# A change to a kernel

A Trainium2 kernel in raw Bass. Each change is traced through the code before it is run; then its result is given, and at the end why.

## The inputs

From the reference program:

~~~python
kernel_name = 'mk_sandwich_d2_jaxref_r8_24cd88'
~~~

The reference program's inputs, by name, type and shape:

~~~text
L0_attn_x: float32 [4, 512, 256]
L0_attn_w_qkv: float32 [6144, 256]
L0_attn_w_o: float32 [256, 2048]
L0_ffn_ln_w: float32 [256]
L0_ffn_ff_ln_w: float32 [256]
L0_ffn_wq: float32 [256, 2048]
L0_ffn_wk: float32 [256, 512]
L0_ffn_wv: float32 [256, 512]
L0_ffn_wo: float32 [2048, 256]
L0_ffn_wg: float32 [256, 16]
L0_ffn_w1: float32 [16, 256, 256]
L0_ffn_w3: float32 [16, 256, 256]
L0_ffn_w2: float32 [16, 256, 256]
L1_attn_ln_q_g: float32 [256]
L1_attn_ln_q_b: float32 [256]
L1_attn_Wq: float32 [256, 256]
L1_attn_bq: float32 [256]
L1_attn_ln_kv_g: float32 [256]
L1_attn_ln_kv_b: float32 [256]
L1_attn_Wkv: float32 [256, 512]
L1_attn_bkv: float32 [512]
L1_attn_ln_h_g: float32 [16]
L1_attn_ln_h_b: float32 [16]
L1_attn_Wo: float32 [256, 256]
L1_attn_bo: float32 [256]
L1_ffn_gate_w: float32 [16, 256]
L1_ffn_w_gate_up: float32 [16, 256, 352]
L1_ffn_w_down: float32 [16, 176, 256]
L1_ffn_shared_gate_up: float32 [256, 704]
L1_ffn_shared_down: float32 [352, 256]
~~~

## The kernel

This version passes the check below. Parts that the changes do not touch are left out, as marked.

~~~python
import numpy as np
from contextlib import ExitStack
import concourse.bass as bass
from concourse import mybir
F32 = mybir.dt.float32
F32R = mybir.dt.float32r
ALU = mybir.AluOpType
ACT = mybir.ActivationFunctionType
AX = mybir.AxisListType
ds = bass.ds
IOA = bass.IndirectOffsetOnAxis
I32 = mybir.dt.int32
U32 = mybir.dt.uint32
P = 128
BATCH, SEQ, DIM = 4, 512, 256
TOKENS = BATCH * SEQ
TILES = TOKENS // P
TB = SEQ // P
KD = DIM // P
# ... lines 20 to 22 left out
A_SCALE = float(1.0 / np.sqrt(A_HD))
NEG = -1e30
EXPERTS, SHARED, TOP_K = 16, 2, 4
M0_HIDDEN, M1_HIDDEN = 256, 176
class Chain:
    def __init__(self, eng, sem):
        self.eng, self.sem, self.n, self.base = eng, sem, 0, 0
# ... lines 30 to 33 left out
    def wait(self, mark=None):
        self.eng.wait_ge(self.sem, self.n + self.base if mark is None else mark)
class Core:
# ... lines 37 to 39 left out
    def sb(self, name, shape, dt=F32):
        return self.ctx.enter_context(self.nc.sbuf_tensor(name, shape, dt))
    def sem(self, name):
        self.sems.append(self.nc.alloc_semaphore(name=name))
        return self.sems[-1]
# ... lines 45 to 48 left out
def attention0(nc, c, w_dram, wo_dram):
    PAIRS = A_HEADS // 2
    U = 2 * BATCH
    with ExitStack() as st:
        def sb(name, shape, dt=F32):
            return st.enter_context(nc.sbuf_tensor(name, shape, dt))
        def pb(name, shape, dt=F32):
            return st.enter_context(nc.psum_tensor(name, shape, dt))
        sem = c.sem
# ... lines 58 to 91 left out
        s_d = sem("a_s_d")
# ... lines 93 to 95 left out
        with nc.Block() as block:
# ... lines 97 to 246 left out
            def _(dve):
# ... lines 248 to 267 left out
                def inverse(i, u):
# ... lines 269 to 271 left out
                    dve.reciprocal(rden[:, slot, :], den[:, slot, :]).then_inc(s_rd, 1)
# ... lines 273 to 317 left out
GROUPS = TILES // TB
def skewed(steps):
    for at in range(GROUPS + max(steps)):
        for level in sorted(steps):
# ... lines 322 to 334 stand in the diff
        sdy, sdx, sdn = sb("sdy", [P, TILES]), sb("sdx", [P, TILES]), sb("sdn", [P, TILES])
        rsy, rsx, rsn = sb("rsy", [P, TILES]), sb("rsx", [P, TILES]), sb("rsn", [P, TILES])
        p_t = [st.enter_context(nc.psum_tensor(f"{name}_pt{i}", [P, SEQ], F32)) for i in range(4)]
        final = out_dram is not None
        has_y = residual and x_dram is None
        has_xn = residual and not final
        split = any(isinstance(o[0], tuple) for o in outs)
        def sems(used, *names):
            return [sem(n) if used else None for n in names]
        s_ld, = sems(x_dram is not None, "loaded")
        s_sum = [sem(f"sum_loaded{g}") for g in range(GROUPS)] if acc else None
        part = sb("part", [P, TILES, DIM]) if acc else None
        s_add, = sems(add is not None, "added")
        s_sty, s_mvy, s_sdy, s_rsy, s_yn, s_x = sems(has_y, "stat_y", "mean_y", "std_y", "rstd_y", "y_norm", "x_sum")
        s_stx, s_mvx, s_sdx, s_rsx, s_xn = sems(has_xn, "stat_x", "mean_x", "std_x", "rstd_x", "x_norm")
        s_scr, s_sdn, s_rsn, s_rows = sems(post is not None, "squares", "std_n", "rstd_n", "rows")
        s_sq, s_stn, s_mvn = sems(post == "ln", "norm_of_x", "stat_n", "mean_n")
        s_tr, s_ht = sems(not final, "transposed", "copied")
        s_hi, = sems(split, "high_part")
        s_out, = sems(final, "stored")
        def tiles(g):
            return range(g * TB, (g + 1) * TB)
        def src_rows(t):
            return rows[:, t // TB, t % TB, :] if post else c.XN[:, t, :]
        with nc.Block() as block:
            @block.sync
            def _(sp):
                if x_dram is not None:
                    for g in range(GROUPS):
                        sp.dma_start(c.X[:, g * TB:(g + 1) * TB, :],
                                     x_dram[g].rearrange("(t p) d -> p t d", p=P)).then_inc(s_ld, 16)
                        sp.wait_ge(s_ld, 16 * (g + 1))
                def rows_of(dram, g):
                    return dram[g * SEQ:(g + 1) * SEQ, 0:DIM].rearrange("(t p) d -> p t d", p=P)
                if acc:
# ... lines 370 to 385 stand in the diff
                        sp.dma_start(out_dram[g].rearrange("(t p) d -> p t d", p=P),
                                     c.X[:, g * TB:(g + 1) * TB, :]).then_inc(s_out, 16)
                    sp.wait_ge(s_out, 16 * GROUPS)
            @block.vector
            def _(dve):
# ... lines 391 to 405 left out
                def inverse(sd, ready, rs, done):
                    def do(g):
                        dve.wait_ge(ready, g + 1)
                        dve.reciprocal(rs[:, g * TB:(g + 1) * TB], sd[:, g * TB:(g + 1) * TB]).then_inc(done, 1)
# ... lines 410 to 418 left out
                def copy_out(g):
# ... lines 420 to 438 left out
                    x.then_inc(s_ht, 1)
# ... lines 440 to 460 left out
                skewed(steps)
            @block.gpsimd
# ... lines 463 to 468 stand in the diff
                    if add == "acc":
                        pool.wait_ge(s_sum[g], 32)
                        pool.tensor_tensor(grp(c.Y, g), grp(c.Y, g), grp(part, g), ALU.add).then_inc(s_add, 1)
                    if add == "xn":
                        pool.tensor_tensor(grp(c.XN, g), grp(c.XN, g), grp(c.Y, g), ALU.add).then_inc(s_add, 1)
                if has_y:
                    for g in range(GROUPS):
                        pool.wait_ge(s_yn, g + 1)
                        pool.tensor_tensor(grp(c.X, g), grp(c.X, g), grp(c.Y, g), ALU.add).then_inc(s_x, 1)
            @block.scalar
            def _(act):
                def root(mv, ready, sd, done):
                    def do(g):
                        act.wait_ge(ready, g + 1)
                        a, b = g * TB, (g + 1) * TB
                        act.activation(sd[:, a:b], mv[:, a:b, 1], ACT.Sqrt, bias=c.eps[:, :]).then_inc(done, 1)
                    return do
                def squares(g):
                    if add == "xn" or residual:
                        act.wait_ge(s_add if add == "xn" else s_xn, g + 1)
                    for t in tiles(g):
                        if t >= 2:
                            act.wait_ge(s_scr, t - 1)
                        act.activation(scratch[:, t % 2, :], c.XN[:, t, :], ACT.Square,
                                       accum_out=mvn[:, t, 0:1] if post == "rms" else c.NORM2[:, t:t + 1]).then_inc(s_scr, 1)
                def rms(g):
                    act.wait_ge(s_scr, TB * (g + 1))
                    a, b = g * TB, (g + 1) * TB
                    act.activation(sdn[:, a:b], mvn[:, a:b, 0], ACT.Sqrt, bias=c.eps[:, :],
                                   scale=1.0 / DIM).then_inc(s_sdn, 1)
# ... lines 499 to 503 left out
                def norm(g):
                    act.wait_ge(s_scr, TB * (g + 1))
                    a, b = g * TB, (g + 1) * TB
                    act.activation(c.NORM[:, a:b], c.NORM2[:, a:b], ACT.Sqrt).then_inc(s_sq, 1)
# ... lines 508 to 522 left out
                if post == "rms":
                    steps[11], steps[12], steps[15] = squares, rms, rms_rows
                if post == "ln":
# ... lines 526 to 531 stand in the diff
                    for g in range(GROUPS):
                        pe.wait_ge(s_rows if post else s_xn, g + 1)
                        if g >= 2:
                            pe.wait_ge(s_ht, g - 1)
                        for k in range(KD):
                            for t in tiles(g):
# ... lines 538 to 543 stand in the diff
B_UNITS = B_PAIRS * B_REP
def attention1(nc, c, w_dram, wo_dram, cos_dram, sin_dram):
    ITEMS = 2 * TB
# ... lines 547 to 549 left out
    RING = 8
    VLAG = CLAG + 1
    TOTAL = B_UNITS * ITEMS
    LOADS = {}
# ... lines 554 to 564 left out
    with ExitStack() as st:
        def sb(name, shape, dt=F32):
            return st.enter_context(nc.sbuf_tensor("b_" + name, shape, dt))
        def pb(name):
            return st.enter_context(nc.psum_tensor("b_" + name, [P, SEQ], F32))
        def sem(name):
            return c.sem("b_" + name)
# ... lines 572 to 807 left out
TOP_K = 4
def moe_dense(nc, c, name, experts, hidden, routed, w13_dram, w2_dram, gate_dram, grouped):
    REST = hidden - P
    packed = REST <= 64
    UP = 64
    WG = 3 * P - (16 if packed else 0) if packed else 4 * P
    PAIRS = experts // 2
    U = 2 * BATCH
    with ExitStack() as st:
        def sb(n, shape, dt=F32):
            return st.enter_context(nc.sbuf_tensor(f"{name}_{n}", shape, dt))
        def pb(n):
            return st.enter_context(nc.psum_tensor(f"{name}_{n}", [P, SEQ], F32))
        def sem(n):
            return c.sem(f"{name}_{n}")
# ... lines 823 to 825 left out
        sg = sb("sg", [P, 2, SEQ])
# ... lines 827 to 829 left out
        gw = sb("gw", [P, KD, routed])
        gw_hi, gw_lo = sb("gw_hi", [P, KD, routed], F32R), sb("gw_lo", [P, KD, routed], F32R)
        lg = sb("lg", [P, TILES, routed])
        ex = sb("ex", [P, TILES, routed])
        wt = sb("wt", [P, TILES, experts])
# ... lines 835 to 837 left out
        top, tsum, tinv = sb("top", [P, TILES]), sb("tsum", [P, TILES]), sb("tinv", [P, TILES])
# ... lines 839 to 844 left out
        s_gw, s_gw1, s_lg, s_lgc = sem("gate_w"), sem("gate_split"), sem("logits"), sem("logits_copied")
        s_dl, s_ex, s_rt = sem("shifted"), sem("exps"), sem("route")
        s_d = sem("dve")
# ... lines 848 to 868 left out
        with nc.Block() as block:
# ... lines 870 to 895 left out
                def logits():
                    pe.wait_ge(s_gw1, 2)
                    for t in range(TILES):
                        if t >= 4:
                            pe.wait_ge(s_lgc, t - 3)
                        rep = DIM // routed
                        parts = [[g[:, k, :].rearrange("p (o n) -> p o n", o=1).to_broadcast([P, rep, routed])
                                  for g in (gw_hi, gw_lo)] for k in range(KD)]
                        hts = [[h[:, k, t * P:(t + 1) * P] for h in (c.HT_hi, c.HT_lo)] for k in range(KD)]
                        out = p_y[t % 4][:, 0:DIM].rearrange("p (o n) -> p o n", o=rep)
                        product(pe, out, list(zip(hts, parts))).then_inc(s_lg, 1)
# ... lines 907 to 1001 left out
            def _(dve):
                chain = Chain(dve, s_d)
                def link(ins):
                    chain.add(ins)
                    chain.wait()
# ... lines 1007 to 1025 left out
                def column(x):
                    return x[:, :].rearrange("p (t o) -> p t o", o=1)
# ... lines 1028 to 1066 left out
                def add_y(i, u):
                    n = i * U + u
                    slot, b = u // BATCH, u % BATCH
                    if b == 0:
                        dve.wait_ge(s_ya, n)
                        e = i * 2 + slot
                        dve.tensor_copy(column_of(slot), wt[:, :, ds(e, 1)]).then_inc(s_we, 1)
# ... lines 1074 to 1087 left out
                def before():
# ... lines 1089 to 1092 left out
                    dve.memset(c.Y[:, :, :], 0.0).then_inc(s_z, 1)
# ... lines 1094 to 1100 left out
NB = (TOKENS * TOP_K + EXPERTS * (P - 1)) // P
NBC = NB + 1
ROWS = TOKENS + P
RCOLS = DIM + EXPERTS
# ... lines 1105 to 1112 stand in the diff
    with ExitStack() as st:
        def sb(n, shape, dt=F32):
            return st.enter_context(nc.sbuf_tensor(f"{name}_{n}", shape, dt))
# ... lines 1116 to 1130 stand in the diff
        CHUNKS = 4
        CHUNK = LISTS // CHUNKS
        l_a, l_b = sb("l_a", [P, 2 * CHUNK, P], F32R), sb("l_b", [P, 2 * CHUNK, NBC], F32R)
        pads, slots = sb("pads", [P, NBC]), sb("slots", [P, NBC], U32)
# ... lines 1135 to 1161 stand in the diff
        s_y, s_ye = sem("down"), sem("y_copied")
        iota = cst[:, 0:P]
        def block_numbers():
            return cst[:, 0:NBC].rearrange("p (o b) -> p o b", o=1).to_broadcast([P, CHUNK, NBC])
        def block_of(i):
            return blk[:, i * CHUNK:(i + 1) * CHUNK].rearrange("p (n o) -> p n o", o=1).to_broadcast([P, CHUNK, NBC])
# ... lines 1168 to 1188 stand in the diff
                    for i, lhs in enumerate((ones, tri)):
                        for r in range(TOP_K):
                            x = pe.matmul(p_cnt[i][:, 0:DIM].rearrange("p (e t) -> p e t", e=EXPERTS), lhs[:, :],
                                          hot[:, :, r, :].rearrange("p t e -> p e t"), start=(r == 0), stop=(r == TOP_K - 1))
                        x.then_inc(s_cnt, 1)
                def lists():
                    for i in range(CHUNKS):
                        pe.wait_ge(s_la, i + 1)
                        pe.wait_ge(s_lb, i + 1)
                        for n in range(i * CHUNK, (i + 1) * CHUNK):
                            at = n % (2 * CHUNK)
# ... lines 1200 to 1210 stand in the diff
                def gate_up(b):
                    if b % 4 == 0 and b < EXPERTS:
                        pe.wait_ge(s_wm[b // 4], 16)
# ... lines 1214 to 1216 left out
                    at = weights_at(b)
# ... lines 1218 to 1222 left out
                def turn_a(b):
# ... lines 1224 to 1227 left out
                    pe.transpose(p_a[b % 2][0:REST, P:2 * P], a[:, b % 2, P:hidden], c.ident[:, :]).then_inc(s_ta, 1)
                def down(b, at):
                    pe.wait_ge(s_at, b + 1)
                    if b >= 2:
                        pe.wait_ge(s_ye, b - 1)
                    for m, rows in enumerate((P, REST)):
# ... lines 1234 to 1240 stand in the diff
                turn_x(0)
                turn_x(1)
                at = {0: gate_up(0)}
                for b in range(NB + 1):
# ... lines 1245 to 1248 left out
                    if b < NB:
                        turn_a(b)
                    if b >= 1:
# ... lines 1252 to 1266 stand in the diff
                    if b >= 2:
                        act.wait_ge(s_h, b - 1)
                    if gain is None:
                        x = act.activation(x_t[:, b % 2, :, :].rearrange("p k n -> p (k n)"), p_x[b % 2][:, 0:DIM], ACT.Copy)
                    else:
                        for k in range(KD):
                            x = act.activation(x_t[:, b % 2, k, :], p_x[b % 2][:, k * P:(k + 1) * P], ACT.Copy,
                                               scale=gain[:, k:k + 1])
                    x.then_inc(s_xt, 1)
                def silu(b):
# ... lines 1277 to 1279 left out
                    act.activation(sg[:, b % 2, :], p_h[b % 2][:, 0:hidden], ACT.Silu).then_inc(s_sg, 1)
                def copy_y(b):
                    act.wait_ge(s_y, b + 1)
                    if b >= 4:
# ... lines 1284 to 1294 stand in the diff
                for b in range(NB + 1):
                    if b + 2 < NB:
                        copy_x(b + 2)
                    if b + 1 < NB:
                        silu(b + 1)
                    if b >= 1:
                        copy_y(b - 1)
# ... lines 1302 to 1328 stand in the diff
            def _(dve):
                chain = Chain(dve, s_d)
                def link(ins):
                    chain.add(ins)
                    chain.wait()
# ... lines 1334 to 1343 stand in the diff
                    shape = [P, TILES, 4, 4]
                    link(dve.tensor_reduce(gmax[:, :, :], grp, AX.X, ALU.max))
                    gt, eq = (cmp[:, i * TILES * 16:(i + 1) * TILES * 16].rearrange("p (t i j) -> p t i j", t=TILES, i=4)
# ... lines 1347 to 1355 left out
                    link(dve.tensor_scalar(grank[:, :, :], grank[:, :, :], 2.0, None, ALU.is_lt))
                    kept = grank[:, :, :].rearrange("p t (g o) -> p t g o", o=1).to_broadcast([P, TILES, 4, n])
                    link(dve.tensor_tensor(grp, grp, kept, ALU.mult))
# ... lines 1359 to 1365 stand in the diff
                    link(dve.tensor_copy(idxf[:, :, :], idx8[:, :, 0:TOP_K]))
                    full = [P, LISTS, EXPERTS]
                    dve.wait_ge(s_cst, 16)
                    numbers = cst[:, 0:EXPERTS].rearrange("p (o e) -> p o e", o=1).to_broadcast(full)
                    chosen = idxf[:, :, :].rearrange("p t (r o) -> p (t r) o", o=1).to_broadcast(full)
                    dve.tensor_tensor(hot[:, :, :, :].rearrange("p t r e -> p (t r) e"), numbers, chosen,
# ... lines 1372 to 1389 stand in the diff
                    link(dve.tensor_tensor_scan(incl[:, :, :].rearrange("p e t -> p (e t)"), seg, p_cnt[0][:, 0:DIM], 0.0,
                                                ALU.mult, ALU.add))
                    more = cmp[:, 0:EXPERTS * 15].rearrange("p (e j) -> p e j", e=EXPERTS)
                    shape = [P, EXPERTS, 15]
                    link(dve.tensor_tensor(more, incl[:, :, TILES - 1:TILES].to_broadcast(shape),
                                           cst[:, M_THR:M_THR + 15].rearrange("p (o j) -> p o j", o=1).to_broadcast(shape), ALU.is_gt))
# ... lines 1396 to 1419 stand in the diff
                    shape = [P, CHUNK, P]
                    dve.tensor_tensor(l_a[:, (i % 2) * CHUNK:(i % 2 + 1) * CHUNK, :],
                                      iota.rearrange("p (o n) -> p o n", o=1).to_broadcast(shape),
# ... lines 1423 to 1431 stand in the diff
                    dve.scalar_tensor_tensor(slots[:, :], p_ix[:, 0:NBC], -1.0, pads[:, :], ALU.add, ALU.add).then_inc(s_slot, 1)
                def block_tables():
                    shape = [P, NBC, EXPERTS]
# ... lines 1435 to 1437 left out
                    link(dve.tensor_reduce(ebp[:, :], view, AX.X, ALU.add))
                    dve.tensor_scalar(w_off[:, :], ebp[:, :], float(WC), float(-WC), ALU.mult, ALU.add).then_inc(s_tab, 1)
# ... lines 1440 to 1447 stand in the diff
                    dve.wait_ge(s_g, b + 1)
                    if b >= 2:
                        dve.wait_ge(s_ta, b - 1)
                    dve.scalar_tensor_tensor(a[:, b % 2, :], sg[:, b % 2, :], gcol[:, b % 4:b % 4 + 1],
                                             p_h[b % 2][:, hidden:HC], ALU.mult, ALU.mult).then_inc(s_a, 1)
                def copy_a(b):
# ... lines 1454 to 1457 left out
                        x = dve.tensor_copy(a_t[:, b % 2, :, :].rearrange("p m n -> p (m n)"), p_a[b % 2][:, 0:2 * P])
                    else:
# ... lines 1460 to 1478 stand in the diff
                gate_column(0)
                for b in range(NB):
                    if b + 1 < NB:
# ... lines 1482 to 1484 left out
C_HEADS, C_HD = 16, 16
C_SLOT = 64
C_PAIRS = C_HEADS // 2
def attention2(nc, c, wq_dram, wkv_dram, wo_dram, bias_dram, bo_dram, gain_dram, cos_dram, sin_dram):
# ... lines 1489 to 1500 left out
    with ExitStack() as st:
        def sb(name, shape, dt=F32):
            return st.enter_context(nc.sbuf_tensor("c_" + name, shape, dt))
        def sem(name):
            return c.sem("c_" + name)
        first = st.enter_context(nc.psum_tensor("c_first", [P, 4, SEQ], F32))
        bank = [first[:, i, :] for i in range(4)]
        bank += [st.enter_context(nc.psum_tensor(f"c_bank{i}", [P, SEQ], F32)) for i in range(4, 8)]
        wq, wkv, wo = sb("wq", [P, KD, DIM]), sb("wkv", [P, KD, W2]), sb("wo", [P, KD, DIM])
        bias, bo = sb("bias", [P, 3 * DIM]), sb("bo", [P, DIM])
        gain = sb("gain", [P, 2, C_HD])
# ... lines 1512 to 1529 left out
        s_w, s_z, s_g, s_h = sem("weights"), sem("zeros"), sem("gains"), sem("h_copied")
        s_p, s_z0, s_scaled = sem("times_gain"), sem("first_zeros"), sem("scaled")
        s_tab, s_proj, s_qk, s_ab, s_r, s_sum = (sem(n) for n in ("tables", "proj", "qk", "products", "rotated", "sum"))
        s_cen, s_sq, s_ssq, s_std, s_rs = (sem(n) for n in ("centred", "square", "square_sum", "std", "rstd"))
# ... lines 1534 to 1537 left out
        s_s2, s_ex, s_pv, s_oe = sem("scores_t"), sem("exp"), sem("pv"), sem("o_copied")
# ... lines 1539 to 1672 left out
                    def square(t):
                        n = b * TB + t
                        act.wait_ge(s_cen, n + 1)
                        act.wait_ge(s_ssq, n)
                        act.activation(sq[:, :], qk[:, t, :], ACT.Square).then_inc(s_sq, 1)
# ... lines 1678 to 1882 left out
def sandwich(nc, x, a_w, a_wo, b_w, b_wo, b_cos, b_sin, m0_w, m0_gate, c_wq, c_wkv, c_wo, c_bias, c_bo, c_gain,
             c_cos, c_sin, m1_w13, m1_w2, m1_gate, ident, a_cos, a_sin, a_mask, b_mask, b_rows, before, scales, m_const, zeros,
             out):
    with ExitStack() as st:
        c = Core(nc, st)
        rows0 = nc.dram_tensor("rows0", (ROWS, RCOLS), F32).ap()
        acc0 = [nc.dram_tensor(f"acc0_{i}", (ROWS, DIM), F32).ap() for i in range(2)]
        c.s_zero, c.zeroed = nc.alloc_semaphore(name="scratch_zeroed"), 3
        c.X, c.XN, c.Y = (c.sb(n, [P, TILES, DIM]) for n in ("X", "XN", "Y"))
        c.ident, c.eps = c.sb("ident", [P, P]), c.sb("eps", [P, 1])
        c.NORM, c.NORM2 = c.sb("norm", [P, TILES]), c.sb("norm_squared", [P, TILES])
        c.scales = c.sb("scales", [P, 6, KD])
        ln_w, ff_ln_w, q_g, q_b, kv_g, kv_b = (c.scales[:, i, :] for i in range(6))
# ... lines 1896 to 1909 left out
        with ExitStack() as raw:
            c.HT = raw.enter_context(nc.sbuf_tensor("HT", [P, KD, TOKENS], F32))
# ... lines 1912 to 1928 left out
        with ExitStack() as split:
            c.HT = split.enter_context(nc.sbuf_tensor("HT0", [P, KD, TOKENS], F32))
            wc = KD * 2 * M0_HIDDEN + 2 * DIM
            c.WM = split.enter_context(nc.sbuf_tensor("WM0", [P, EXPERTS * wc], F32))
# ... lines 1933 to 1945 stand in the diff
            norm_stage(nc, c, "n3", add="acc", acc=acc0, post="ln", outs=((c.HTq, q_g, q_b), (c.HTkv, kv_g, kv_b)))
            attention2(nc, c, c_wq, c_wkv, c_wo, c_bias, c_bo, c_gain, c_cos, c_sin)
            c.free_semaphores()
        with ExitStack() as split:
            c.HT_hi, c.HT_lo = (split.enter_context(nc.sbuf_tensor(n, [P, KD, TOKENS], F32R)) for n in ("HT1_hi", "HT1_lo"))
            norm_stage(nc, c, "n4", outs=(((c.HT_hi, c.HT_lo), None, None),))
            c.before = split.enter_context(nc.sbuf_tensor("before1", [P, EXPERTS, EXPERTS], F32))
# ... lines 1953 to 1960 left out
def tables():
    f = np.float32
    pos = np.arange(SEQ, dtype=f)
# ... lines 1964 to 1982 left out
    m_const = np.zeros((P, M_COLS), f)
# ... lines 1984 to 1990 left out
    before = (expert[None, :] < expert[:, None]).astype(f)[None]
# ... lines 1992 to 2022 left out
    gate = np.concatenate([gu[:, :, :n], np.stack([sgu[:, :n], sgu[:, n:2 * n]])])
# ... lines 2024 to 2051 left out
~~~

## The check

Each version is built for the chip and then run in the instruction-level simulator with its race detector on. The run must end, and the outputs must be finite and agree with the reference within bounds. A version can fail by a data race, a semaphore race, a deadlock, NaN or inf, wrong values, a read of memory that it has not written, or a refusal by the build. The simulator fills memory that was never written with NaN and refuses most reads of bytes that still belong to an earlier tile.

## Change 1, to the kernel above

~~~diff
--- before.py
+++ after.py
@@ -322,13 +322,14 @@
             if 0 <= at - level < GROUPS:
                 steps[level](at - level)
 def norm_stage(nc, c, name, x_dram=None, add=None, residual=True, post=None, outs=(), out_dram=None,
-               fetch=None, store=None, keep=None, acc=None):
+               fetch=None, store=None, keep=None, acc=None, gate=None,
+               rows_in=None):
     with ExitStack() as st:
         def sb(n, shape, dt=F32):
             return st.enter_context(nc.sbuf_tensor(f"{name}_{n}", shape, dt))
         def sem(n):
             return c.sem(f"{name}_{n}")
-        rows = sb("rows", [P, GROUPS, TB, DIM]) if post else None
+        rows = (rows_in if rows_in is not None else sb("rows", [P, GROUPS, TB, DIM])) if post else None
         scratch = sb("scratch", [P, 2, DIM])
         sty, stx, stn = sb("sty", [P, TILES, 6]), sb("stx", [P, TILES, 6]), sb("stn", [P, TILES, 6])
         mvy, mvx, mvn = sb("mvy", [P, TILES, 2]), sb("mvx", [P, TILES, 2]), sb("mvn", [P, TILES, 2])
@@ -370,16 +371,16 @@
                     for g in range(GROUPS):
                         for dst, src in zip((c.Y, part), acc):
                             sp.dma_start(dst[:, g * TB:(g + 1) * TB, :], rows_of(src, g)).then_inc(s_sum[g], 16)
+                if gate is not None:
+                    sp.dma_start(c.gw[:, :, :], gate).then_inc(c.s_gw, 16)
                 if keep is not None:
                     for g in range(GROUPS):
                         sp.dma_start(rows_of(keep, g), c.XN[:, g * TB:(g + 1) * TB, :]).then_inc(c.s_kept, 16)
                 if store is not None:
                     for g in range(GROUPS):
-                        fetch(sp, g)
                         sp.wait_ge(s_rows if post else s_xn, g + 1)
                         src = rows[:, g, :, :] if post else c.XN[:, g * TB:(g + 1) * TB, :]
                         sp.dma_start(rows_of(store, g), src).then_inc(c.s_stored, 16)
-                    sp.wait_ge(c.s_stored, 16 * GROUPS)
                 if final:
                     for g in range(GROUPS):
                         sp.wait_ge(s_x, g + 1)
@@ -463,6 +464,9 @@
             def _(pool):
                 def grp(b, g):
                     return b[:, g * TB:(g + 1) * TB, :]
+                if fetch is not None:
+                    for g in range(GROUPS):
+                        fetch(pool, g)
                 for g in range(GROUPS):
                     if add == "y":
                         pool.tensor_tensor(grp(c.Y, g), grp(c.Y, g), grp(c.XN, g), ALU.add).then_inc(s_add, 1)
@@ -526,6 +530,15 @@
                     steps[11], steps[12] = squares, norm
                     steps[13] = root(mvn, s_mvn, sdn, s_sdn)
                 skewed(steps)
+            def logits(pe, g):
+                if g == 0:
+                    pe.wait_ge(c.s_gw, 16)
+                pe.wait_ge(s_ht, g + 1)
+                for t in tiles(g):
+                    for k in range(KD):
+                        x = pe.matmul(c.p_lg[:, t * EXPERTS:(t + 1) * EXPERTS], c.HT[:, k, t * P:(t + 1) * P], c.gw[:, k, :],
+                                      start=(k == 0), stop=(k == 1))
+                x.then_inc(c.s_lg, 1)
             if not final:
                 @block.tensor
                 def _(pe):
@@ -538,6 +551,10 @@
                                 x = pe.transpose(p_t[2 * (g % 2) + k][:, (t % TB) * P:(t % TB + 1) * P],
                                                  src_rows(t)[:, k * P:(k + 1) * P], c.ident[:, :])
                         x.then_inc(s_tr, 1)
+                        if gate is not None and g >= 1:
+                            logits(pe, g - 1)
+                    if gate is not None:
+                        logits(pe, GROUPS - 1)
 B_HEADS, B_KV, B_HD = 32, 8, 64
 B_PAIRS = B_KV // 2
 B_REP = B_HEADS // B_KV
@@ -1105,8 +1122,7 @@
 LISTS = TILES * TOP_K
 M_TRI, M_SEG, M_THR, M_TOK, M_DUMP = P, 2 * P, 4 * P, 4 * P + 16, 5 * P - 96
 M_COLS = M_DUMP + 1
-def moe(nc, c, name, hidden, shared, gate_dram, const_dram, before_dram, rows_dram, acc_dram, w_of, s_wm, shared_dram, gain,
-        grouped):
+def moe(nc, c, name, hidden, const_dram, rows_dram, acc_dram, s_wm, gain, grouped):
     HC = 2 * hidden
     WC = KD * HC + 2 * DIM
     REST = hidden - P
@@ -1116,15 +1132,15 @@
         def sem(n):
             return c.sem(f"{name}_{n}")
         wm = c.WM
-        gw = sb("gw", [P, KD, EXPERTS])
         cst = sb("cst", [P, M_COLS])
+        RING = 8
         tri, ones = sb("tri", [P, P], F32R), sb("ones", [P, P], F32R)
         lg, ex, wt = sb("lg", [P, TILES, EXPERTS]), sb("ex", [P, TILES, EXPERTS]), sb("wt", [P, TILES, EXPERTS])
         top8, idx8 = sb("top8", [P, TILES, 8]), sb("idx8", [P, TILES, 8], U32)
         idxf = sb("idxf", [P, TILES, TOP_K])
         hot = sb("hot", [P, TILES, TOP_K, EXPERTS], F32R)
         tsum, tinv = sb("tsum", [P, TILES]), sb("tinv", [P, TILES])
-        incl, pos = sb("incl", [P, EXPERTS, TILES]), sb("pos", [P, EXPERTS, TILES])
+        incl, pos = sb("incl", [P, EXPERTS, TILES]), sb("pos", [P, TILES, EXPERTS])
         nbx, inb, base, base_p = (sb(n, [P, EXPERTS]) for n in ("nbx", "inb", "base", "base_p"))
         posr, blk, off = (sb(n, [P, LISTS]) for n in ("posr", "blk", "off"))
         posi, blki, offi = (sb(n, [P, LISTS], I32) for n in ("posi", "blki", "offi"))
@@ -1135,27 +1151,33 @@
         ebp, w_off = sb("ebp", [P, NBC]), sb("w_off", [P, NBC], I32)
         gmax, grank = sb("gmax", [P, TILES, 4]), sb("grank", [P, TILES, 4])
         plain = c.Y[:, :, :].rearrange("p t d -> p (t d)")
+        two = plain[:, 12 * DIM:14 * DIM].rearrange("p (t r e) -> p t r e", t=TILES, r=2)
+        l_d = plain[:, 0:2 * CHUNK * NBC].rearrange("p (s n b) -> p s n b", s=2, n=CHUNK)
         x_t = plain[:, 0:2 * DIM].rearrange("p (s k n) -> p s k n", s=2, k=KD)
         sg, a = (plain[:, i * DIM:i * DIM + 2 * hidden].rearrange("p (s n) -> p s n", s=2) for i in (2, 4))
         a_t = plain[:, 6 * DIM:8 * DIM].rearrange("p (s m n) -> p s m n", s=2, m=2)
         ys = plain[:, 8 * DIM:12 * DIM].rearrange("p (s n) -> p s n", s=4)
+        less = sb("less", [P, TILES])
+        s_less = sem("less")
         gsel, gcol = sb("gsel", [P, 4, EXPERTS]), sb("gcol", [P, 4])
         spare = c.XN[:, :, :].rearrange("p t d -> p (t d)")
-        cmp = spare[:, 0:NBC * EXPERTS]
+        cmp = spare[:, TILES * DIM - NBC * EXPERTS:TILES * DIM]
         l_r = spare[:, 0:2 * CHUNK * NBC].rearrange("p (s n b) -> p s n b", s=2, n=CHUNK)
-        hot_b = spare[:, NBC * EXPERTS:2 * NBC * EXPERTS].rearrange("p (b e) -> p b e", b=NBC)
-        xg = spare[:, 2 * NBC * EXPERTS:2 * NBC * EXPERTS + 4 * RCOLS].rearrange("p (s n) -> p s n", s=4)
-        bank = [st.enter_context(nc.psum_tensor(f"{name}_p{i}", [P, SEQ], F32)) for i in range(8)]
+        hot_b = spare[:, 0:NBC * EXPERTS].rearrange("p (b e) -> p b e", b=NBC)
+        xg = spare[:, NBC * EXPERTS:NBC * EXPERTS + RING * RCOLS].rearrange("p (s n) -> p s n", s=RING)
+        EARLY = (TILES * DIM - 2 * NBC * EXPERTS) // RCOLS
+        bank = [c.p_lg] + [st.enter_context(nc.psum_tensor(f"{name}_p{i}", [P, SEQ], F32)) for i in range(1, 8)]
         p_x, p_h, p_a, p_y = bank[0:2], bank[2:4], bank[4:6], bank[6:8]
-        p_lg, p_cnt, p_ix = bank[0:2], bank[2:4], bank[4]
-        s_cst, s_gw, s_gain = sem("constants"), sem("gate_w"), sem("gates_stored")
-        s_one, s_lg = sem("ones"), sem("logits")
+        p_cnt, p_ix = bank[2:4], bank[4]
+        s_cst, s_gain, s_one, s_top = sem("constants"), sem("gates_stored"), sem("ones"), sem("largest")
+        s_sum = sem("gate_sums")
         s_dl, s_ex, s_wt = sem("shifted"), sem("exps"), sem("gates")
         s_hot, s_cnt = sem("one_hot"), sem("counts")
-        s_la, s_lr, s_lb = (sem(n) for n in ("list_a", "list_raw", "list_b"))
+        s_pos, s_la, s_lr, s_ld, s_lb = (sem(n) for n in ("positions", "list_a", "list_raw", "list_distance", "list_b"))
+        s_sq = sem("list_square")
         s_ix, s_slot, s_tab = sem("slot_part"), sem("slots"), sem("tables")
         s_d = sem("dve")
-        s_xg = [sem(f"gathered{i}") for i in range(4)]
+        s_xg = [sem(f"gathered{i}") for i in range(RING)]
         s_acc = [sem(f"summed{i}") for i in range(2)]
         s_tx, s_xt, s_h, s_sg = sem("x_transposed"), sem("x_copied"), sem("gate_up"), sem("silu")
         s_g, s_a, s_ta, s_at = sem("gate_column"), sem("act_product"), sem("a_transposed"), sem("a_copied")
@@ -1168,21 +1190,12 @@
         with nc.Block() as block:
             @block.sync
             def _(sp):
-                sp.dma_start(gw[:, :, :], gate_dram).then_inc(s_gw, 16)
                 sp.dma_start(cst[:, :], const_dram).then_inc(s_cst, 16)
-                sp.wait_ge(s_wt, 1)
+                sp.wait_ge(s_wt, 3)
                 sp.dma_start(rows_dram[0:TOKENS, DIM:RCOLS].rearrange("(t p) e -> p t e", p=P), wt[:, :, :]).then_inc(s_gain, 16)
                 sp.wait_ge(s_gain, 16)
             @block.tensor
             def _(pe):
-                def logits():
-                    pe.wait_ge(s_gw, 16)
-                    for t in range(TILES):
-                        for k in range(KD):
-                            x = pe.matmul(p_lg[t // 8][:, (t % 8) * EXPERTS:(t % 8 + 1) * EXPERTS],
-                                          c.HT[:, k, t * P:(t + 1) * P], gw[:, k, :], start=(k == 0), stop=(k == 1))
-                        if t % 8 == 7:
-                            x.then_inc(s_lg, 1)
                 def counts():
                     pe.wait_ge(s_one, 2)
                     pe.wait_ge(s_hot, 1)
@@ -1200,11 +1213,11 @@
                             x = pe.matmul(p_ix[:, 0:NBC], l_a[:, at, :], l_b[:, at, :], start=(n == 0), stop=(n == LISTS - 1))
                         x.then_inc(s_ix, 1)
                 def turn_x(b):
-                    pe.wait_ge(s_xg[b % 4], 16 * (b // 4 + 1))
+                    pe.wait_ge(s_xg[b % RING], 16 * (b // RING + 1))
                     if b >= 2:
                         pe.wait_ge(s_xt, b - 1)
                     for k in range(KD):
-                        x = pe.transpose(p_x[b % 2][:, k * P:(k + 1) * P], xg[:, b % 4, k * P:(k + 1) * P], c.ident[:, :])
+                        x = pe.transpose(p_x[b % 2][:, k * P:(k + 1) * P], xg[:, b % RING, k * P:(k + 1) * P], c.ident[:, :])
                     x.then_inc(s_tx, 1)
                 def weights_at(b):
                     return pe.value_load(w_off[0:1, b:b + 1], min_val=0, max_val=(EXPERTS - 1) * WC)
@@ -1234,7 +1247,6 @@
                         x = pe.matmul(p_y[b % 2][:, 0:DIM], a_t[0:rows, b % 2, m, :],
                                       wm[0:rows, ds(at + (KD * HC + m * DIM), DIM)], start=(m == 0), stop=(m == 1))
                     x.then_inc(s_y, 1)
-                logits()
                 counts()
                 lists()
                 pe.wait_ge(s_tab, 1)
@@ -1252,15 +1264,26 @@
                         down(b - 1, at.pop(b - 1))
             @block.scalar
             def _(act):
+                def tokens_of(i, q):
+                    t = i * (CHUNK // TOP_K) + q
+                    return cst[:, M_TOK + t:M_TOK + t + 1]
+                def part_b(i, q):
+                    at = (i % 2) * CHUNK + q * TOP_K
+                    return l_b[:, at:at + TOP_K, :]
                 def list_b(i):
                     act.wait_ge(s_lr, i + 1)
-                    if i >= 2:
-                        act.wait_ge(s_ix, i - 1)
                     for q in range(CHUNK // TOP_K):
-                        t = i * (CHUNK // TOP_K) + q
-                        at = (i % 2) * CHUNK + q * TOP_K
-                        x = act.activation(l_b[:, at:at + TOP_K, :], l_r[:, i % 2, q * TOP_K:(q + 1) * TOP_K, :], ACT.Copy,
-                                           scale=cst[:, M_TOK + t:M_TOK + t + 1])
+                        x = act.activation(part_b(i, q), l_r[:, i, q * TOP_K:(q + 1) * TOP_K, :], ACT.Copy, scale=tokens_of(i, q))
+                    x.then_inc(s_lb, 1)
+                def square(i):
+                    act.wait_ge(s_ld, i + 1)
+                    act.activation(l_d[:, i, :, :], l_d[:, i, :, :], ACT.Square).then_inc(s_sq, 1)
+                def list_b_of_square(i):
+                    act.wait_ge(s_sq, i + 1)
+                    act.wait_ge(s_ix, i + 1)
+                    for q in range(CHUNK // TOP_K):
+                        x = act.activation(part_b(CHUNKS // 2 + i, q), l_d[:, i, q * TOP_K:(q + 1) * TOP_K, :], ACT.Relu,
+                                           bias=tokens_of(CHUNKS // 2 + i, q), scale=less[:, 4 * (2 + i) + q:4 * (2 + i) + q + 1])
                     x.then_inc(s_lb, 1)
                 def copy_x(b):
                     act.wait_ge(s_tx, b + 1)
@@ -1284,11 +1307,18 @@
                         act.wait_ge(s_acc[b % 2], 16 * (b // 2 - 1))
                     act.activation(ys[:, b % 4, :], p_y[b % 2][:, 0:DIM], ACT.Copy).then_inc(s_ye, 1)
                 act.wait_ge(s_cst, 16)
+                act.activation(ones[:, :], cst[:, M_SEG + 1:M_SEG + 2].to_broadcast([P, P]), ACT.Copy).then_inc(s_one, 1)
                 act.activation(tri[:, :], cst[:, M_TRI:M_TRI + P], ACT.Copy).then_inc(s_one, 1)
                 act.wait_ge(s_dl, 1)
                 act.activation(ex[:, :, :], ex[:, :, :], ACT.Exp).then_inc(s_ex, 1)
-                for i in range(CHUNKS):
-                    list_b(i)
+                act.activation(less[:, :], cst[:, M_TOK:M_TOK + TILES], ACT.Copy, scale=-1.0).then_inc(s_less, 1)
+                act.wait_ge(s_less, 1)
+                list_b(0)
+                square(0)
+                list_b(1)
+                square(1)
+                list_b_of_square(0)
+                list_b_of_square(1)
                 copy_x(0)
                 copy_x(1)
                 silu(0)
@@ -1302,27 +1332,44 @@
             @block.gpsimd
             def _(pool):
                 def gather(b):
-                    if b >= 4:
-                        pool.wait_ge(s_tx, b - 3)
-                        pool.wait_ge(s_g, b - 3)
-                    pool.indirect_dma_start(out=xg[:, b % 4, :], out_offset=None, in_=rows_dram[:, :],
-                                            in_offset=IOA(ap=slots[:, b:b + 1], axis=0)).then_inc(s_xg[b % 4], 16)
+                    pool.indirect_dma_start(out=xg[:, b % RING, :], out_offset=None, in_=rows_dram[:, :],
+                                            in_offset=IOA(ap=slots[:, b:b + 1], axis=0)).then_inc(s_xg[b % RING], 16)
                 def add_rows(b):
                     pool.wait_ge(s_ye, b + 1)
                     if b >= 2:
                         pool.wait_ge(s_acc[b % 2], 16 * (b // 2))
                     pool.indirect_dma_start(out=acc_dram[b % 2][:, :], out_offset=IOA(ap=slots[:, b:b + 1], axis=0),
                                             in_=ys[:, b % 4, :], in_offset=None, compute_op=ALU.add).then_inc(s_acc[b % 2], 16)
+                full = [P, TILES, EXPERTS]
+                pool.wait_ge(s_top, 1)
+                pool.tensor_tensor(ex[:, :, :], lg[:, :, :], top8[:, :, 0:1].to_broadcast(full), ALU.subtract).then_inc(s_dl, 1)
+                pool.wait_ge(c.s_stored, 16 * c.stored)
+                pool.wait_ge(s_hot, 1)
+                pool.tensor_tensor(two, hot[:, :, 0:2, :].bitcast(F32), hot[:, :, 2:4, :].bitcast(F32), ALU.add).then_inc(s_wt, 1)
+                pool.wait_ge(s_wt, 1)
+                pool.tensor_tensor(wt[:, :, :], two[:, :, 0, :], two[:, :, 1, :], ALU.add).then_inc(s_wt, 1)
+                pool.wait_ge(s_wt, 2)
+                pool.wait_ge(s_ex, 1)
+                pool.tensor_tensor(wt[:, :, :], wt[:, :, :], ex[:, :, :], ALU.mult).then_inc(s_ex, 1)
+                pool.wait_ge(s_sum, 1)
+                pool.tensor_tensor(wt[:, :, :], wt[:, :, :], tinv[:, :].rearrange("p (t o) -> p t o", o=1).to_broadcast(full),
+                                   ALU.mult).then_inc(s_wt, 1)
+                pool.wait_ge(s_pos, 1)
+                for i in range(CHUNKS // 2):
+                    pool.tensor_tensor(l_d[:, i, :, :], block_numbers(), block_of(CHUNKS // 2 + i), ALU.subtract).then_inc(s_ld, 1)
                 pool.wait_ge(c.s_zero, 16 * c.zeroed)
-                pool.wait_ge(c.s_stored, 16 * c.stored)
+                pool.wait_ge(c.s_kept, 16 * c.kept)
                 pool.wait_ge(s_gain, 16)
                 pool.wait_ge(s_slot, 1)
-                for b in range(4):
+                for b in range(EARLY):
+                    gather(b)
+                pool.wait_ge(s_tab, 1)
+                for b in range(EARLY, RING):
                     gather(b)
                 for b in range(NB):
-                    if b + 4 < NB:
-                        gather(b + 4)
                     add_rows(b)
+                    if b + RING < NB:
+                        gather(b + RING)
                 for i in range(2):
                     pool.wait_ge(s_acc[i], 16 * ((NB + 1 - i) // 2))
             @block.vector
@@ -1334,10 +1381,8 @@
                 def four(x, shape):
                     return x.to_broadcast(shape)
                 def logits_in():
-                    for h in range(2):
-                        dve.wait_ge(s_lg, h + 1)
-                        x = dve.tensor_copy(lg[:, 8 * h:8 * (h + 1), :].rearrange("p t e -> p (t e)"), p_lg[h][:, 0:8 * EXPERTS])
-                    link(x)
+                    dve.wait_ge(c.s_lg, GROUPS)
+                    link(dve.tensor_copy(lg[:, :, :].rearrange("p t e -> p (t e)"), c.p_lg[:, 0:TILES * EXPERTS]))
                 def keep_groups():
                     n = EXPERTS // 4
                     grp = lg[:, :, :].rearrange("p t (g n) -> p t g n", g=4)
@@ -1359,7 +1404,8 @@
                 def choose():
                     for t in range(TILES):
                         x = dve.max(top8[:, t, :], lg[:, t, :])
-                    link(x)
+                    x.then_inc(s_top, 1)
+                    dve.wait_ge(s_top, 1)
                     for t in range(TILES):
                         x = dve.max_index(idx8[:, t, :], top8[:, t, :], lg[:, t, :])
                     link(x)
@@ -1372,18 +1418,12 @@
                                       ALU.is_equal).then_inc(s_hot, 1)
                 def column(x):
                     return x.rearrange("p (t o) -> p t o", o=1)
-                def gates():
-                    full = [P, TILES, EXPERTS]
-                    dve.wait_ge(s_hot, 1)
-                    dve.tensor_tensor(ex[:, :, :], lg[:, :, :], top8[:, :, 0:1].to_broadcast(full), ALU.subtract).then_inc(s_dl, 1)
-                    link(dve.tensor_reduce(wt[:, :, :], hot[:, :, :, :].bitcast(F32).rearrange("p t r e -> p t e r"), AX.X, ALU.add))
-                    dve.wait_ge(s_ex, 1)
-                    link(dve.tensor_tensor(wt[:, :, :], wt[:, :, :], ex[:, :, :], ALU.mult))
+                def gate_sums():
+                    dve.wait_ge(s_ex, 2)
                     link(dve.tensor_reduce(tsum[:, :], ex[:, :, :] if grouped else wt[:, :, :], AX.X, ALU.add))
-                    link(dve.reciprocal(tinv[:, :], tsum[:, :]))
                     if grouped:
-                        link(dve.tensor_scalar(tinv[:, :], tinv[:, :], 16.0, None, ALU.mult))
-                    dve.tensor_tensor(wt[:, :, :], wt[:, :, :], column(tinv[:, :]).to_broadcast(full), ALU.mult).then_inc(s_wt, 1)
+                        link(dve.tensor_scalar(tsum[:, :], tsum[:, :], 1.0 / 16.0, None, ALU.mult))
+                    dve.reciprocal(tinv[:, :], tsum[:, :]).then_inc(s_sum, 1)
                 def positions():
                     seg = cst[:, M_SEG:M_SEG + DIM]
                     dve.wait_ge(s_cnt, 1)
@@ -1396,24 +1436,26 @@
                     link(dve.tensor_reduce(nbx[:, :], more, AX.X, ALU.add))
                     link(dve.tensor_tensor_scan(inb[:, :], cst[:, M_SEG + 1:M_SEG + 2].to_broadcast([P, EXPERTS]), nbx[:, :], 0.0,
                                                 ALU.mult, ALU.add))
+                    gate_sums()
                     link(dve.tensor_tensor(base[:, :], inb[:, :], nbx[:, :], ALU.subtract))
                     link(dve.tensor_tensor(base[:, :], base[:, :], cst[:, 0:EXPERTS], ALU.add))
                     dve.tensor_scalar(base_p[:, :], base[:, :], float(P), None, ALU.mult)
                     dve.wait_ge(s_cnt, 2)
-                    link(dve.tensor_tensor(pos[:, :, :].rearrange("p e t -> p (e t)"), incl[:, :, :].rearrange("p e t -> p (e t)"),
+                    link(dve.tensor_tensor(incl[:, :, :].rearrange("p e t -> p (e t)"), incl[:, :, :].rearrange("p e t -> p (e t)"),
                                            p_cnt[1][:, 0:DIM], ALU.add))
-                    link(dve.tensor_tensor(pos[:, :, :], pos[:, :, :],
-                                           base_p[:, :].rearrange("p (e o) -> p e o", o=1).to_broadcast([P, EXPERTS, TILES]), ALU.add))
+                    link(dve.tensor_tensor(pos[:, :, :], incl[:, :, :].rearrange("p e t -> p t e"),
+                                           base_p[:, :].rearrange("p (o e) -> p o e", o=1).to_broadcast([P, TILES, EXPERTS]), ALU.add))
                     picked = cmp[:, 0:LISTS * EXPERTS].rearrange("p (t r e) -> p t r e", t=TILES, r=TOP_K)
                     link(dve.tensor_tensor(picked, hot[:, :, :, :].bitcast(F32),
-                                           pos[:, :, :].rearrange("p e (t o) -> p t o e", o=1).to_broadcast([P, TILES, TOP_K, EXPERTS]),
+                                           pos[:, :, :].rearrange("p t (o e) -> p t o e", o=1).to_broadcast([P, TILES, TOP_K, EXPERTS]),
                                            ALU.mult))
                     link(dve.tensor_reduce(posr[:, :], picked.rearrange("p t r e -> p (t r) e"), AX.X, ALU.add))
                     link(dve.tensor_copy(posi[:, :], posr[:, :]))
                     dve.tensor_scalar(blki[:, :], posi[:, :], 7, None, ALU.logical_shift_right)
                     link(dve.tensor_scalar(offi[:, :], posi[:, :], P - 1, None, ALU.bitwise_and))
-                    dve.tensor_copy(blk[:, :], blki[:, :])
+                    dve.tensor_copy(blk[:, :], blki[:, :]).then_inc(s_pos, 1)
                     link(dve.tensor_copy(off[:, :], offi[:, :]))
+                    dve.wait_ge(s_pos, 1)
                 def list_a(i):
                     if i >= 2:
                         dve.wait_ge(s_ix, i - 1)
@@ -1423,9 +1465,7 @@
                                       off[:, i * CHUNK:(i + 1) * CHUNK].rearrange("p (n o) -> p n o", o=1).to_broadcast(shape),
                                       ALU.is_equal).then_inc(s_la, 1)
                 def list_r(i):
-                    if i >= 2:
-                        dve.wait_ge(s_lb, i - 1)
-                    dve.tensor_tensor(l_r[:, i % 2, :, :], block_numbers(), block_of(i), ALU.is_equal).then_inc(s_lr, 1)
+                    dve.tensor_tensor(l_r[:, i, :, :], block_numbers(), block_of(i), ALU.is_equal).then_inc(s_lr, 1)
                 def slot_lists():
                     dve.wait_ge(s_ix, CHUNKS)
                     link(dve.tensor_scalar(pads[:, :], p_ix[:, 0:NBC], 0.0, cst[:, M_DUMP:M_DUMP + 1], ALU.is_equal, ALU.mult))
@@ -1440,8 +1480,8 @@
                     link(dve.tensor_tensor(hot_b, cst[:, 1:1 + EXPERTS].rearrange("p (o e) -> p o e", o=1).to_broadcast(shape),
                                            ebp[:, :].rearrange("p (b o) -> p b o", o=1).to_broadcast(shape), ALU.is_equal))
                 def gate_column(b):
-                    dve.wait_ge(s_xg[b % 4], 16 * (b // 4 + 1))
-                    link(dve.tensor_tensor(gsel[:, b % 4, :], xg[:, b % 4, DIM:RCOLS], hot_b[:, b, :], ALU.mult))
+                    dve.wait_ge(s_xg[b % RING], 16 * (b // RING + 1))
+                    link(dve.tensor_tensor(gsel[:, b % 4, :], xg[:, b % RING, DIM:RCOLS], hot_b[:, b, :], ALU.mult))
                     dve.tensor_reduce(gcol[:, b % 4:b % 4 + 1], gsel[:, b % 4, :], AX.X, ALU.add).then_inc(s_g, 1)
                 def product(b):
                     dve.wait_ge(s_sg, b + 1)
@@ -1460,19 +1500,17 @@
                         dve.tensor_copy(a_t[:, b % 2, 0, :], p_a[b % 2][:, 0:P])
                         x = dve.tensor_copy(a_t[0:REST, b % 2, 1, :], p_a[b % 2][0:REST, P:2 * P])
                     x.then_inc(s_at, 1)
-                dve.memset(sg[:, 0, 0:P], 1.0).then_inc(s_d, 1)
-                chain.n += 1
-                chain.wait()
-                dve.tensor_copy(ones[:, :], sg[:, 0, 0:P]).then_inc(s_one, 1)
-                dve.wait_ge(c.s_kept, 16 * c.kept)
                 logits_in()
                 if grouped:
+                    dve.wait_ge(c.s_stored, 16 * c.stored)
                     keep_groups()
                 choose()
-                gates()
+                dve.wait_ge(c.s_kept, 16 * c.kept)
+                dve.wait_ge(c.s_stored, 16 * c.stored)
                 positions()
                 for i in range(CHUNKS):
-                    list_r(i)
+                    if i < CHUNKS // 2:
+                        list_r(i)
                     list_a(i)
                 slot_lists()
                 block_tables()
@@ -1933,13 +1971,16 @@
             s_wm = [c.sem(f"m0_weights{i}") for i in range(GROUPS)]
             c.s_kept, c.s_stored = c.sem("m0_kept"), c.sem("m0_stored")
             c.kept = c.stored = GROUPS
-            def fetch(sp, g):
+            c.gw = split.enter_context(nc.sbuf_tensor("gate0", [P, KD, EXPERTS], F32))
+            c.p_lg = split.enter_context(nc.psum_tensor("logits0", [P, SEQ], F32))
+            c.s_lg, c.s_gw = c.sem("m0_logits"), c.sem("m0_gate_w")
+            def fetch(pool, g):
                 n = EXPERTS // GROUPS
-                sp.dma_start(c.WM[:, g * n * wc:(g + 1) * n * wc].rearrange("p (e n) -> p e n", e=n),
+                pool.dma_start(c.WM[:, g * n * wc:(g + 1) * n * wc].rearrange("p (e n) -> p e n", e=n),
                              m0_w[g * n:(g + 1) * n].rearrange("e p n -> p e n")).then_inc(s_wm[g], 16)
             norm_stage(nc, c, "n2", residual=False, post="rms", outs=((c.HT, ff_ln_w, None),), fetch=fetch, store=rows0,
-                       keep=acc0[0])
-            moe(nc, c, "m0", M0_HIDDEN, 0, m0_gate, m_const, before, rows0, acc0, None, s_wm, None, ff_ln_w, False)
+                       keep=acc0[0], gate=m0_gate, rows_in=c.Y[:, :, :].rearrange("p (g t) d -> p g t d", g=GROUPS))
+            moe(nc, c, "m0", M0_HIDDEN, m_const, rows0, acc0, s_wm, ff_ln_w, False)
             c.free_semaphores()
         with ExitStack() as two:
             c.HTq, c.HTkv = (two.enter_context(nc.sbuf_tensor(n, [P, KD, TOKENS], F32)) for n in ("HTq", "HTkv"))
~~~

### Trace

1. Inventory, in diff order.
 - `norm_stage` signature: adds `gate`, `rows_in`; `rows` may now be a view of `c.Y`.
 - norm sync queue: loads `c.gw` (`c.s_gw`); drops `fetch(sp, g)` and the closing `c.s_stored` wait.
 - norm gpsimd: issues the four `fetch` DMAs (`s_wm`).
 - norm tensor: `logits(pe, g)` into `c.p_lg`, `c.s_lg`.
 - `moe` buffers: `RING = 8`, `pos` transposed, new views `two`, `l_d`, moved `cmp`, `hot_b`, `xg`; bank 0 is `c.p_lg`.
 - moe queues: sync waits `s_wt` 3; scalar makes `ones`, `less`, squares; gpsimd takes the gate arithmetic, `l_d` and new gather order; vector loses `gates` and the `sg` memset, gains `gate_sums`.
 - `sandwich`: allocates `gate0`, `logits0`, two semaphores; new calls.

2. `rows` in `c.Y`. n2 has `residual=False` and no `add`, so `has_y` is false and none of the printed n2 lines touches `c.Y` otherwise. The view is [128,4,4,256], as the old buffer was. Later n3 reloads `c.Y` by DMA, and the old moe already used it as scratch, so its content need not survive.

3. Who covers the removed `sp.wait_ge(c.s_stored, 16 * GROUPS)`? The stores still read `c.Y` when moe begins. First writers of `plain` there: `two`, after `pool.wait_ge(c.s_stored, 16 * c.stored)`; `l_d`, later on the same queue; scalar's `square`, after `s_ld`. The old memset of `sg` by the vector engine, which would have raced, is gone, and `ones` now comes from `cst[:, M_SEG + 1]`, the column the scan also uses as its factor. `x_t`, `sg`, `a`, `a_t`, `ys` follow gathers, so they follow the same wait.

4. Is `c.XN` reused before its keep DMA is finished? The first `spare` write is `more` (in `cmp`), after `dve.wait_ge(c.s_kept, 16 * c.kept)`. The `grouped` path would write `cmp` earlier, but this call passes False. Pool also waits `s_kept` before adding into `acc_dram[0]`.

5. Logits. Loop: g=0 transposes; g=1 transposes then logits(0) with `s_ht` ≥ 1; g=3 then logits(2); after the loop logits(3) with `s_ht` ≥ 4. One `s_ht` per group, and copying group g needs only `s_tr` for g, already issued: no cycle. Lines 420 to 438 are left out, so the copy's body is unseen; the visible `x.then_inc(s_ht, 1)` ends it.
 - Accumulation: t writes columns 16t to 16t+15 of one bank. The Trainium skill's PSUM page says `first_mm` clears bits over the whole bank, not data. Groups k=0, k=1 run consecutively for one t, so no other group is open when bits clear. t=15 ends at column 256 of 512.
 - `c.s_lg` reaches 4; vector waits GROUPS = 4, then copies 256 columns into `lg` [128,16,16] in the same t-major order.
 - Banks: n2 needs 4+1; moe 1+7 = 8. Bank 0 is later written by `turn_x(0)`, which depends on slots computed after the copy.

6. Space: n2 loses the 16 KiB `rows`; additions are 128 bytes of `gate0` (moved from moe) and 64 of `less`. Growth is negligible.

7. Overlays of `spare` (4096 elements). NB = 10224//128 = 79, NBC = 80, NBC·16 = 1280. `cmp` 2816..4096; `hot_b` 0..1280; `l_r` 2·16·80 = 2560, so 0..2560; `xg` 1280..3456, slots of 272. EARLY = 1536//272 = 5, slots 0 to 4 end at 2640, below `cmp`. Slot 5 (2640..2912) hits `cmp`; it waits `s_tab`, set by `w_off` after the linked reduce of `view`. Slots 0 to 4 hit `l_r`: its readers `list_b(0)`, `list_b(1)` precede `s_lb` 2, `s_ix` 4 and `s_slot`. `hot_b` lies below `xg` and is written after `slot_lists`. Disjoint or ordered everywhere.

8. Overlays of `plain`. `l_d` 0..2560, `two` 3072..3584, `ys` 2048..3072. `copy_x(0)` overwrites `l_d`, but `s_tx` 1 needs gather 0, hence `s_ix` 4, hence the last `s_lb`, which completes after `list_b_of_square(1)`.

9. Gate chain across queues.
 - `s_top` is raised by the last max; pool subtracts into `ex`, `s_dl` 1; scalar exponentiates, `s_ex` 1.
 - Pool: `two`, `s_wt` 1; sum, `s_wt` 2; after `s_ex` ≥ 1 the product, `s_ex` 2.
 - Vector `gate_sums` waits `s_ex` 2, reduces `wt`, inverts, `s_sum` 1; pool scales `wt`, `s_wt` 3; sync stores.
 Could `s_ex` ≥ 1 be met by pool's own increment? That comes after the wait, so only scalar's can. In-place `wt` is written after `s_sum`, which follows the linked reduce. Pool's consecutive operations each have a wait between producer and reader. All pool operands are SBUF, and its F32R `hot` inputs are bitcast to F32. Vector reads `hot` in `picked` after `s_cnt`, which follows `s_hot` through the tensor queue.

10. Deadlock? Vector stalls in `gate_sums` for pool, which needs stores, `s_hot` and exp; exp needs only `s_cst` and `s_dl`. Nothing there needs vector's later work. Scalar: list_b(0) needs `s_lr` 1; square(0) needs `s_ld` 1, after `s_pos`, which precedes lists. list_b_of_square(0) waits `s_ix` 1, fed by `s_la` 1, `s_lb` 1. Vector's list_a(2) waits the same `s_ix` 1, list_a(3) `s_ix` 2. Progress holds.

11. Values of the squared form. For chunks 2 and 3, `Relu(tok − tok·d²)` is tok at d=0, zero or below otherwise. Indices match: `less[:, 4*(2+i)+q]` and t = (2+i)·4+q. 79²·2048 is about 12.8 million, below 2^24, exact in fp32. M_TOK's filling is left out; positive token numbers fit the slot formula, which subtracts 1 and treats zero as padding.
 `pos`: `incl` plus counts in place, then the transposed view plus `base_p` over e; `picked` broadcasts [t, o, e] over r. The same sums as before. Doing 1/(sum/16) is only reached when grouped.

12. Gather reuse without the old `s_tx`, `s_g` waits. gather(8) follows add_rows(0), whose `s_ye` ≥ 1 implies down(0), hence `s_at`, `s_ta`, `s_a`, hence product(0) after gate column 0, and turn_x(0) earlier on the tensor queue. So both readers of slot 0 are done. Middle: gather(40) follows `s_ye` ≥ 33, slot 0, thresholds 16·6 at block 40. Last: b=70 issues gather(78). Block b+2's gather was issued after add_rows(b−6), so lookahead does not starve; copy_y(4) waits `s_acc[0]` ≥ 16, given by add_rows(0). The gather reads rows after `s_zero`, `s_stored` (earlier on pool) and `s_gain`.

13. `fetch` on pool: plain float32 copies with 6 KiB runs, legal there, still met by `s_wm` waits in `gate_up`. The new arguments match the call; the left-out lines cannot be checked for dropped names.

14. Weighing. No fault was established. The riskiest access is pool and scalar writing `c.Y` scratch while row stores may be in flight; `pool.wait_ge(c.s_stored, 16 * c.stored)` ahead of `two` closes it. Slot reuse is closed by `pool.wait_ge(s_ye, b + 1)`. The forecast is a pass, with residual risk in the unseen copy and table lines.

Verdict before the run: it passes the check (chance of passing: 84 in 100).

### Result

The version passed the check. It also gave the right result on a Trainium2 chip.

## Why change 1 passed

A near version read memory that it had not written, or went out of bounds:

~~~text
RuntimeError: Attempt to read data for sbuf tensor n2_rows (id: 80) accessed memory that's potentially conflicting with
  - m0_lg (line 1130, 
~~~

From that version to this one (the hunks that bear on the fault; one other is left out):

~~~diff
--- before.py
+++ after.py
@@ -323,5 +323,6 @@
                 steps[level](at - level)
 def norm_stage(nc, c, name, x_dram=None, add=None, residual=True, post=None, outs=(), out_dram=None,
-               fetch=None, store=None, keep=None, acc=None, gate=None):
+               fetch=None, store=None, keep=None, acc=None, gate=None,
+               rows_in=None):
     with ExitStack() as st:
         def sb(n, shape, dt=F32):
@@ -329,5 +330,5 @@
         def sem(n):
             return c.sem(f"{name}_{n}")
-        rows = sb("rows", [P, GROUPS, TB, DIM]) if post else None
+        rows = (rows_in if rows_in is not None else sb("rows", [P, GROUPS, TB, DIM])) if post else None
         scratch = sb("scratch", [P, 2, DIM])
         sty, stx, stn = sb("sty", [P, TILES, 6]), sb("stx", [P, TILES, 6]), sb("stn", [P, TILES, 6])
@@ -1307,4 +1308,5 @@
                     act.activation(ys[:, b % 4, :], p_y[b % 2][:, 0:DIM], ACT.Copy).then_inc(s_ye, 1)
                 act.wait_ge(s_cst, 16)
+                act.activation(ones[:, :], cst[:, M_SEG + 1:M_SEG + 2].to_broadcast([P, P]), ACT.Copy).then_inc(s_one, 1)
                 act.activation(tri[:, :], cst[:, M_TRI:M_TRI + P], ACT.Copy).then_inc(s_one, 1)
                 act.wait_ge(s_dl, 1)
@@ -1342,4 +1344,5 @@
                 pool.wait_ge(s_top, 1)
                 pool.tensor_tensor(ex[:, :, :], lg[:, :, :], top8[:, :, 0:1].to_broadcast(full), ALU.subtract).then_inc(s_dl, 1)
+                pool.wait_ge(c.s_stored, 16 * c.stored)
                 pool.wait_ge(s_hot, 1)
                 pool.tensor_tensor(two, hot[:, :, 0:2, :].bitcast(F32), hot[:, :, 2:4, :].bitcast(F32), ALU.add).then_inc(s_wt, 1)
@@ -1498,13 +1501,11 @@
                         x = dve.tensor_copy(a_t[0:REST, b % 2, 1, :], p_a[b % 2][0:REST, P:2 * P])
                     x.then_inc(s_at, 1)
-                dve.memset(sg[:, 0, 0:P], 1.0).then_inc(s_d, 1)
-                chain.n += 1
-                chain.wait()
-                dve.tensor_copy(ones[:, :], sg[:, 0, 0:P]).then_inc(s_one, 1)
-                dve.wait_ge(c.s_kept, 16 * c.kept)
                 logits_in()
                 if grouped:
+                    dve.wait_ge(c.s_stored, 16 * c.stored)
                     keep_groups()
                 choose()
+                dve.wait_ge(c.s_kept, 16 * c.kept)
+                dve.wait_ge(c.s_stored, 16 * c.stored)
                 positions()
                 for i in range(CHUNKS):
@@ -1979,5 +1980,5 @@
                              m0_w[g * n:(g + 1) * n].rearrange("e p n -> p e n")).then_inc(s_wm[g], 16)
             norm_stage(nc, c, "n2", residual=False, post="rms", outs=((c.HT, ff_ln_w, None),), fetch=fetch, store=rows0,
-                       keep=acc0[0], gate=m0_gate)
+                       keep=acc0[0], gate=m0_gate, rows_in=c.Y[:, :, :].rearrange("p (g t) d -> p g t d", g=GROUPS))
             moe(nc, c, "m0", M0_HIDDEN, m_const, rows0, acc0, s_wm, ff_ln_w, False)
             c.free_semaphores()
~~~

The easiest place to break is the removed `sp.wait_ge(c.s_stored, 16 * GROUPS)`. Without it, `norm_stage` ends while the DMAs of `rows_of(store, g)` may still be reading `rows`.

In the near version, `rows` was `sb("rows", ...)`, released when the stage's `ExitStack` closed. The message says that a read of `n2_rows` met bytes conflicting with `m0_lg`. The likely pair is a store still in flight and the copy into `lg` in `logits_in`, which had no `c.s_stored` wait before it.

This version passes `rows_in=c.Y[:, :, :].rearrange(...)`. `c.Y` is allocated in `sandwich` and outlives the stage, so no new tensor can take those bytes. Reuse inside `c.Y` then has to wait: `pool.wait_ge(c.s_stored, 16 * c.stored)` stands before `two`, and `l_d`, `x_t`, `sg` and the rest follow from it. The vector `memset` of `sg`, which would have written the new home of the rows early, is gone; `ones` comes from `cst`.

Two rules decide the case. The message shows that a released tensor's bytes may not be reused under a pending read. The Trainium skill's DMA page says that only the full completion count means the transfer is done.

The trace in hindsight. The forecast was right. Step 3 decided it: it asked who replaces the removed `c.s_stored` wait, and followed every first writer of `plain` to `pool.wait_ge(c.s_stored, 16 * c.stored)`, noting also the removed `sg` memset. It did not state the other half, that moving `rows` to `c.Y` keeps its bytes from being handed to `m0_lg`; step 2 checked only shape and use.

Recounted numbers hold: 79 blocks, `EARLY` 5, slot 5 at 2640..2912, `gather(78)` at b=70. In step 11 "zero or below otherwise" holds for the argument of `Relu`, whose result there is zero.

Steps 3 and 11 guessed at `cst` contents, step 5 at the copy body, step 7 at `view`, and step 13 at names in left-out lines; the pass, with a right result on the chip, settles these for this run.

To carry over. When a stage's closing wait on its store DMAs is dropped, check that the source buffer outlives the stage, and that the first writer of each later view over it waits for the full completion count.
